# Conditioning matmuls split into two 64-row halves that run in separate row tiles, with a new phase order over the PSUM banks

A Trainium2 kernel in raw Bass, reviewed for correctness before it was run.

## The reference

~~~python
import numpy as np
import jax
import jax.numpy as jnp
def _softmax(x, axis=-1):
    return jax.nn.softmax(x, axis=axis)
def _gelu(x):
    return jax.nn.gelu(x, approximate=True)
def _silu(x):
    return jax.nn.silu(x)
def _sigmoid(x):
    return jax.nn.sigmoid(x)
def _layernorm(x, axis=-1, eps=1e-05):
    m = jnp.mean(x, axis=axis, keepdims=True)
    v = jnp.var(x, axis=axis, keepdims=True)
    return (x - m) / jnp.sqrt(v + eps)
def _scatter_add(tgt, idx, src, axis=0):
    return tgt.at[idx].add(src)
def _segment_sum(src, seg, n):
    return jax.ops.segment_sum(src, seg, n)
kernel_name = 'mk_adaln_ffn_d2_seqx_r8_ae1ce8'
def setup_inputs(seed: int=0):
    np.random.seed(seed)
    _w = jnp.asarray
    def _rec_inputs():
        import jax
        import jax.numpy as jnp
        _rk = jax.random.key(seed)
        x = -0.000125 + 0.9999 * jax.random.normal(jax.random.fold_in(_rk, 1), (64, 32, 512), jnp.float32)
        _lenS = 32 - jax.random.randint(jax.random.fold_in(_rk, 7), (64,), 0, max(1, 32 // 4) + 1, jnp.int32)
        _lenS2 = 32 - jax.random.randint(jax.random.fold_in(_rk, 8), (64,), 0, max(1, 32 // 4) + 1, jnp.int32)
        cond_128 = 0.0061147 + 1.02565 * jax.random.normal(jax.random.fold_in(_rk, 11), (64, 128), jnp.float32)
        fside_S_0 = -0.022604 + 0.987366 * jax.random.normal(jax.random.fold_in(_rk, 12), (32,), jnp.float32)
        return (x, cond_128, fside_S_0)
    x, cond_128, fside_S_0 = _rec_inputs()
    def _L0_cond_setup():
        import jax, jax.numpy as jnp
        import numpy as np
        K = 8
        T = 1.0
        D_EMBD = 128
        IN_C = 32
        OUT_C = 32
        BS = 32
        H = 512
        HID = 128
        key = jax.random.key(seed)
        ks = jax.random.split(key, 10)
        s = lambda fan_in: 1.0 / np.sqrt(fan_in)
        return {'x': jax.random.normal(ks[0], (BS, IN_C, H), dtype=jnp.float32), 'embedding': jax.random.normal(ks[1], (BS, D_EMBD), dtype=jnp.float32), 'W0': jax.random.normal(ks[2], (D_EMBD, HID), dtype=jnp.float32) * s(D_EMBD), 'b0': jnp.zeros((HID,), dtype=jnp.float32), 'W1': jax.random.normal(ks[3], (HID, HID), dtype=jnp.float32) * s(HID), 'b1': jnp.zeros((HID,), dtype=jnp.float32), 'W2': jax.random.normal(ks[4], (HID, K), dtype=jnp.float32) * s(HID), 'b2': jnp.zeros((K,), dtype=jnp.float32), 'weight': jax.random.normal(ks[5], (K, OUT_C, IN_C, 1), dtype=jnp.float32) * s(IN_C), 'bias_k': jax.random.normal(ks[6], (K, OUT_C), dtype=jnp.float32) * 0.1}
    _L0_cond_all = _L0_cond_setup()
    _L0_cond_in = {k: v for k, v in _L0_cond_all.items() if k in ('W0', 'b0', 'W1', 'b1', 'W2', 'b2', 'weight', 'bias_k')}
    del _L0_cond_all
    def _L0_ffn_setup():
        import jax, jax.numpy as jnp
        import numpy as np
        H = 512
        I = 1376
        R = 32
        NLEV = 16
        Q_ZERO = 7.5
        Q_STEP = 0.005
        LR_SCALE = 0.02
        def _qlinear(x, q, scale, A, Bm):
            w = (q.astype(jnp.float32) - Q_ZERO) * (scale * Q_STEP)[:, None]
            y = jnp.einsum('bsh,oh->bso', x, w)
            return y + LR_SCALE * (x @ A @ Bm)
        key = jax.random.key(seed)
        ks = jax.random.split(key, 13)
        B, S = (2, 256)
        inp = {'x': jax.random.normal(ks[0], (B, S, H), jnp.float32), 'gate_q': jax.random.randint(ks[1], (I, H), 0, NLEV, jnp.int32), 'gate_scale': jax.random.uniform(ks[2], (I,), jnp.float32), 'gate_A': jax.random.normal(ks[3], (H, R), jnp.float32), 'gate_B': jax.random.normal(ks[4], (R, I), jnp.float32), 'up_q': jax.random.randint(ks[5], (I, H), 0, NLEV, jnp.int32), 'up_scale': jax.random.uniform(ks[6], (I,), jnp.float32), 'up_A': jax.random.normal(ks[7], (H, R), jnp.float32), 'up_B': jax.random.normal(ks[8], (R, I), jnp.float32), 'down_q': jax.random.randint(ks[9], (H, I), 0, NLEV, jnp.int32), 'down_scale': jax.random.uniform(ks[10], (H,), jnp.float32), 'down_A': jax.random.normal(ks[11], (I, R), jnp.float32), 'down_B': jax.random.normal(ks[12], (R, H), jnp.float32)}
        return inp
    _L0_ffn_all = _L0_ffn_setup()
    _L0_ffn_in = {k: v for k, v in _L0_ffn_all.items() if k in ('gate_q', 'gate_scale', 'gate_A', 'gate_B', 'up_q', 'up_scale', 'up_A', 'up_B', 'down_q', 'down_scale', 'down_A', 'down_B')}
    del _L0_ffn_all
    def _L1_cond_setup():
        import jax, jax.numpy as jnp
        import numpy as np
        from jax import lax
        N, C_IN, L = (32, 32, 512)
        C_OUT, K, GROUPS = (32, 9, 4)
        C_DIM, PAD, STRIDE = (128, 4, 1)
        key = jax.random.key(seed)
        k1, k2, k3, k4, k5 = jax.random.split(key, 5)
        x = jax.random.normal(k1, (N, C_IN, L), dtype=jnp.float32)
        c = jax.random.normal(k2, (N, C_DIM), dtype=jnp.float32)
        weight = jax.random.normal(k3, (C_OUT, C_IN // GROUPS, K), dtype=jnp.float32)
        c_weight = jax.random.normal(k4, (C_OUT, C_DIM), dtype=jnp.float32)
        bias = jax.random.normal(k5, (C_OUT,), dtype=jnp.float32)
        return {'x': x, 'c': c, 'weight': weight, 'c_weight': c_weight, 'bias': bias}
    _L1_cond_all = _L1_cond_setup()
    _L1_cond_in = {k: v for k, v in _L1_cond_all.items() if k in ('weight', 'c_weight')}
    del _L1_cond_all
    def _L1_ffn_setup():
        import jax, jax.numpy as jnp
        import numpy as np
        FP8_MAX = 448.0
        K = 512
        N = 512
        def _compute_scale(t):
            amax = jnp.max(jnp.abs(t))
            return FP8_MAX / jnp.maximum(amax, 1e-12)
        def _quantize_fp8(t, scale):
            return jnp.clip(t * scale, -FP8_MAX, FP8_MAX).astype(jnp.float8_e4m3fn)
        key = jax.random.key(seed)
        kx, kw = jax.random.split(key)
        x = jax.random.normal(kx, (8, 256, K), dtype=jnp.float32)
        weight = jax.random.normal(kw, (K, N), dtype=jnp.float32) * 0.02
        return {'x': x, 'weight': weight}
    _L1_ffn_all = _L1_ffn_setup()
    _L1_ffn_in = {k: v for k, v in _L1_ffn_all.items() if k in ('weight',)}
    del _L1_ffn_all
    return {'x': x, 'cond_128': cond_128, 'fside_S_0': fside_S_0, 'L0_cond_W0': _L0_cond_in['W0'], 'L0_cond_b0': _L0_cond_in['b0'], 'L0_cond_W1': _L0_cond_in['W1'], 'L0_cond_b1': _L0_cond_in['b1'], 'L0_cond_W2': _L0_cond_in['W2'], 'L0_cond_b2': _L0_cond_in['b2'], 'L0_cond_weight': _L0_cond_in['weight'], 'L0_cond_bias_k': _L0_cond_in['bias_k'], 'L0_ffn_gate_q': _L0_ffn_in['gate_q'], 'L0_ffn_gate_scale': _L0_ffn_in['gate_scale'], 'L0_ffn_gate_A': _L0_ffn_in['gate_A'], 'L0_ffn_gate_B': _L0_ffn_in['gate_B'], 'L0_ffn_up_q': _L0_ffn_in['up_q'], 'L0_ffn_up_scale': _L0_ffn_in['up_scale'], 'L0_ffn_up_A': _L0_ffn_in['up_A'], 'L0_ffn_up_B': _L0_ffn_in['up_B'], 'L0_ffn_down_q': _L0_ffn_in['down_q'], 'L0_ffn_down_scale': _L0_ffn_in['down_scale'], 'L0_ffn_down_A': _L0_ffn_in['down_A'], 'L0_ffn_down_B': _L0_ffn_in['down_B'], 'L1_cond_weight': _L1_cond_in['weight'], 'L1_cond_c_weight': _L1_cond_in['c_weight'], 'L1_ffn_weight': _L1_ffn_in['weight']}
def reference(x, cond_128, fside_S_0, L0_cond_W0, L0_cond_b0, L0_cond_W1, L0_cond_b1, L0_cond_W2, L0_cond_b2, L0_cond_weight, L0_cond_bias_k, L0_ffn_gate_q, L0_ffn_gate_scale, L0_ffn_gate_A, L0_ffn_gate_B, L0_ffn_up_q, L0_ffn_up_scale, L0_ffn_up_A, L0_ffn_up_B, L0_ffn_down_q, L0_ffn_down_scale, L0_ffn_down_A, L0_ffn_down_B, L1_cond_weight, L1_cond_c_weight, L1_ffn_weight):
    import jax
    import jax.numpy as jnp
    def _L0_cond_ref(x, embedding, W0, b0, W1, b1, W2, b2, weight, bias_k):
        import jax, jax.numpy as jnp
        import numpy as np
        K = 8
        T = 1.0
        D_EMBD = 128
        IN_C = 32
        OUT_C = 32
        BS = 32
        H = 512
        HID = 128
        h = jax.nn.gelu(embedding @ W0 + b0, approximate=False)
        h = jax.nn.gelu(h @ W1 + b1, approximate=False)
        att = jax.nn.softmax((h @ W2 + b2) / T, axis=-1)
        agg_w = jnp.einsum('bk,koi->boi', att, weight[..., 0])
        agg_b = att @ bias_k
        out = jnp.einsum('boi,bih->boh', agg_w, x) + agg_b[:, :, None]
        return out
    def _L0_ffn_ref(x, gate_q, gate_scale, gate_A, gate_B, up_q, up_scale, up_A, up_B, down_q, down_scale, down_A, down_B):
        import jax, jax.numpy as jnp
        import numpy as np
        H = 512
        I = 1376
        R = 32
        NLEV = 16
        Q_ZERO = 7.5
        Q_STEP = 0.005
        LR_SCALE = 0.02
        def _qlinear(x, q, scale, A, Bm):
            w = (q.astype(jnp.float32) - Q_ZERO) * (scale * Q_STEP)[:, None]
            y = jnp.einsum('bsh,oh->bso', x, w)
            return y + LR_SCALE * (x @ A @ Bm)
        g = _qlinear(x, gate_q, gate_scale, gate_A, gate_B)
        u = _qlinear(x, up_q, up_scale, up_A, up_B)
        h = jax.nn.silu(g) * u
        return _qlinear(h, down_q, down_scale, down_A, down_B)
    def _L1_cond_ref(x, c, weight, c_weight, bias):
        import jax, jax.numpy as jnp
        import numpy as np
        from jax import lax
        N, C_IN, L = (32, 32, 512)
        C_OUT, K, GROUPS = (32, 9, 4)
        C_DIM, PAD, STRIDE = (128, 4, 1)
        out = lax.conv_general_dilated(x, weight, window_strides=(STRIDE,), padding=[(PAD, PAD)], dimension_numbers=('NCH', 'OIH', 'NCH'), feature_group_count=GROUPS)
        ctx = jnp.einsum('nd,od->no', c, c_weight)
        out = out + ctx[:, :, None] + bias[None, :, None]
        return out
    def _L1_ffn_ref(x, weight):
        import jax, jax.numpy as jnp
        import numpy as np
        FP8_MAX = 448.0
        K = 512
        N = 512
        def _compute_scale(t):
            amax = jnp.max(jnp.abs(t))
            return FP8_MAX / jnp.maximum(amax, 1e-12)
        def _quantize_fp8(t, scale):
            return jnp.clip(t * scale, -FP8_MAX, FP8_MAX).astype(jnp.float8_e4m3fn)
        B, S, _ = x.shape
        x2 = x.reshape(-1, K)
        x_scale = _compute_scale(x2)
        w_scale = _compute_scale(weight)
        x_fp8 = _quantize_fp8(x2, x_scale)
        w_fp8 = _quantize_fp8(weight.T, w_scale)
        out = jnp.matmul(x_fp8.astype(jnp.float32), w_fp8.T.astype(jnp.float32))
        out = out * (1.0 / x_scale * (1.0 / w_scale))
        return out.reshape(B, S, N)
    x = x + _L0_ffn_ref(_L0_cond_ref(x, cond_128, L0_cond_W0, L0_cond_b0, L0_cond_W1, L0_cond_b1, L0_cond_W2, L0_cond_b2, L0_cond_weight, L0_cond_bias_k), L0_ffn_gate_q, L0_ffn_gate_scale, L0_ffn_gate_A, L0_ffn_gate_B, L0_ffn_up_q, L0_ffn_up_scale, L0_ffn_up_A, L0_ffn_up_B, L0_ffn_down_q, L0_ffn_down_scale, L0_ffn_down_A, L0_ffn_down_B)
    x = x + _L1_ffn_ref(_L1_cond_ref(x, cond_128, L1_cond_weight, L1_cond_c_weight, fside_S_0), L1_ffn_weight)
    return x
_drawn_inputs = setup_inputs
def setup_inputs(seed=0):
    import zlib
    import numpy as np
    out = dict(_drawn_inputs(seed))
    spreads = {'L0_cond_b0': (0.0, 0.1), 'L0_cond_b1': (0.0, 0.1), 'L0_cond_b2': (0.0, 0.1)}
    factors = {}
    for name, (base, spread) in spreads.items():
        noise = np.random.default_rng([zlib.crc32(name.encode()), seed]).standard_normal(out[name].shape)
        drawn = base * np.exp(spread * noise) if base else spread * noise
        out[name] = jnp.asarray(drawn.astype(out[name].dtype))
    for name, factor in factors.items():
        out[name] = (out[name] * factor).astype(out[name].dtype)
    return out
~~~

## The kernel before

This version passed the check below.

Parts that the change does not touch are left out, as marked.

~~~python
from contextlib import ExitStack
from concourse import mybir
F32 = mybir.dt.float32
F32R = mybir.dt.float32r
BF16 = mybir.dt.bfloat16
I32 = mybir.dt.int32
ACT = mybir.ActivationFunctionType
ALU = mybir.AluOpType
AX_X = mybir.AxisListType.X
P = 128
B, S, H = 64, 32, 512
TOKENS = B * S
I = 1376
R = 32
EXPERTS = 8
TAPS, PAD = 9, 4
CONV_GROUPS = 4
Q_ZERO, Q_STEP, LR_SCALE = 7.5, 0.005, 0.02
FP8_MAX, AMAX_MIN = 448.0, 1e-12
HC = H // P
IC = -(-I // P)
GROUPS = TOKENS // P
GB = P // S
TILE = 512
TILES = TOKENS // TILE
TG = TILE // P
PHASES = H // P
SHIFTS = 3
Q = 2 * GB
CG = S // CONV_GROUPS
STEPS = (1,) + (2,) * (GROUPS // 2 - 1) + (1,)
RING = 8
OUTS = 4
WARM = (4, 2, 1, 6, 1, 2)
LRC = R * I // P
MIX_BANK, BIAS_BANK = 5, 4
FIRST_BANK = (6, 3, 7, MIX_BANK)
EARLY = 6
XT = 4
CONV_AFTER = (3, 3, 2, 8)
CONV_FROM = tuple(sum(CONV_AFTER[:j]) for j in range(TG))
XMAX, WMAX = PHASES * GROUPS, PHASES * GROUPS + 2
W_SPREAD = 5
W_EACH = 3
W_STEPS = 4
ROUND_SCALE, ROUND_MIN = 2.0 ** 20, 1.5 * 2.0 ** 14
COND_WIDTHS = (B, P, P, EXPERTS, 1, 1, EXPERTS)
COND_AT = tuple(sum(COND_WIDTHS[:n]) for n in range(len(COND_WIDTHS)))
COND_COLS = sum(COND_WIDTHS)
OB = P // S
def width(ic):
    return min(P, I - ic * P)
def build(nc, x, cond_pack, cond_w, bias_k, gate_q, up_q, gate_s, up_s,
          lr_a, lr_b, down_q, down_s, down_a, down_b, conv_w, ctx_w, fside, ffn_w,
          batch_mask, ident_in, sel_in, turned, bias_row, lr_b_rows, out):
    with ExitStack() as ctx:
        def sb(name, shape, dt, stack=ctx):
            return stack.enter_context(nc.sbuf_tensor(name, shape, dt))
        def sem(name):
            return ctx.enter_context(nc.semaphore(name))
        ps = ctx.enter_context(nc.psum_tensor("ps", [P, 8, 512], F32))
        x_nat = sb("x_nat", [P, GROUPS, H], F32)
        conv_wt = sb("conv_wt", [P, SHIFTS, 2, P], F32R)
        ctx_rhs = sb("ctx_rhs", [P, GB, S], F32R)
        ctx_pick = sb("ctx_pick", [P, GROUPS], F32R)
        stage = sb("stage", [P, 2, H], F32R)
        diag = sb("diag", [P, P], F32)
        ident = sb("ident", [P, P], F32)
# ... lines 69 to 80 left out
        agg_b = sb("agg_b", [P, TOKENS], F32)
        mix = sb("mix", [P, GROUPS, P], F32)
        a_buf = sb("a_buf", [P, 2, TILE], F32)
        b_buf = sb("b_buf", [P, 2, TILE], F32)
# ... lines 85 to 124 left out
        cond_sb, w0_sb, w1_sb, w2_sb, b0_sb, b1_sb, b2_sb = (
            cond_in_sb[0:rows, COND_AT[n]:COND_AT[n] + COND_WIDTHS[n]]
            for n, rows in enumerate((P, P, P, P, P, P, B)))
        phase2 = ExitStack()
        t_t = sb("t_t", [P, HC, TOKENS], F32, phase2)
# ... lines 130 to 135 left out
        o_buf = sb("o_buf", [P, OUTS, 2 * H], F32, phase2)
        phase2.close()
        xt = [t[:] for t in xt_own] + [
            t[:].rearrange("p c t -> p (c t)")[:, 0:Q * (P + 2)].rearrange("p (q n) -> p q n", q=Q)
            for t in (x1_hi, x1_lo)]
        w_max, w_inv, x_max, x_inv, w_scale, w_round, x_scale, x_round, out_scale, out_inv = (
            small[:, n:n + 1] for n in range(10))
        conv_part = b_buf
        ffn_f = mix[:].rearrange("p g q -> p (g q)")
        ffn_q = agg_b[:, 0:TOKENS // 2].bitcast(BF16)
        w_abs16 = agg_b[:, TOKENS // 2:TOKENS // 2 + H // 2].bitcast(BF16)
        w_m16 = agg_b[:, TOKENS // 2 + H // 2:TOKENS // 2 + H].bitcast(BF16)
        w_plus = agg_b[:, TOKENS // 2 + H:TOKENS // 2 + 2 * H]
        cond_in = sem("cond_in")
        mixw_in = sem("mixw_in")
        sel_w_in = sem("sel_w_in")
        x_in = [sem(f"x_in{t}") for t in range(TILES)]
        lr_in = sem("lr_in")
        lrb_in = sem("lrb_in")
        lrb_stored, lrb_laid = sem("lrb_stored"), sem("lrb_laid")
        scale_in = sem("scale_in")
        down_in = sem("down_in")
        conv_in = sem("conv_in")
        q_in = [sem(f"q_in{n}") for n in range(RING)]
        ffn_in = sem("ffn_in")
        out_done = [sem(f"out_done{n}") for n in range(OUTS)]
        const_set = sem("const_set")
        mix_zero = sem("mix_zero")
        h0_mm, h0_act = sem("h0_mm"), sem("h0_act")
        h1_mm, h1_act = sem("h1_mm"), sem("h1_act")
        logit_mm = sem("logit_mm")
        soft = sem("soft")
        exp_done = sem("exp_done")
        att_tr = sem("att_tr")
        att_ready = sem("att_ready")
        mix_mm = sem("mix_mm")
        mix_ready, mix_saved, mix_rest = sem("mix_ready"), sem("mix_saved"), sem("mix_rest")
        aggb_mm, aggb_ready = sem("aggb_mm"), sem("aggb_ready")
        row_mm, row_ready, row_stored, row_in = sem("row_mm"), sem("row_ready"), sem("row_stored"), sem("row_in")
        ctx_mm, ctx_sum, ctx_full = sem("ctx_mm"), sem("ctx_sum"), sem("ctx_full")
        ctx_hi, ctx_ready = sem("ctx_hi"), sem("ctx_ready")
        q_ready = sem("q_ready")
        scale_ready = sem("scale_ready")
        lra_hi, lra_ready = sem("lra_hi"), sem("lra_ready")
        lrb_hi, lrb_ready = sem("lrb_hi"), sem("lrb_ready")
        down_hi, down_ready = sem("down_hi"), sem("down_ready")
        conv_hi, conv_ready = sem("conv_hi"), sem("conv_ready")
        cond_mm = sem("cond_mm")
        xs_ready = sem("xs_ready")
        x1_hi_ready, x1_lo_ready = sem("x1_hi_ready"), sem("x1_lo_ready")
        p_mm, p_hi_ready, p_lo_ready = sem("p_mm"), sem("p_hi_ready"), sem("p_lo_ready")
        sel_mm, t4_hi_ready, t4_lo_ready = sem("sel_mm"), sem("t4_hi_ready"), sem("t4_lo_ready")
        q_mm, l_mm = sem("q_mm"), sem("l_mm")
        ag_ready, au_ready = sem("ag_ready"), sem("au_ready")
        g_ready, u_ready = sem("g_ready"), sem("u_ready")
        silu_ready, h_ready = sem("silu_ready"), sem("h_ready")
        h_hi_ready, h_lo_ready = sem("h_hi_ready"), sem("h_lo_ready")
        down_mm = sem("down_mm")
        pd_mm, pd_hi_ready, pd_lo_ready = sem("pd_mm"), sem("pd_hi_ready"), sem("pd_lo_ready")
        seld_mm = sem("seld_mm")
        t4d_hi_ready, t4d_lo_ready = sem("t4d_hi_ready"), sem("t4d_lo_ready")
        down_l_mm = sem("down_l_mm")
        yq_ready, y_ready, x2_ready = sem("yq_ready"), sem("y_ready"), sem("x2_ready")
        stage_hi_ready, stage_lo_ready = sem("stage_hi_ready"), sem("stage_lo_ready")
        stored = sem("stored")
        xt_in = [sem(f"xt_in{n}") for n in range(XT)]
        xt_zero = sem("xt_zero")
        conv_mm, part_out, z_ready = sem("conv_mm"), sem("part_out"), sem("z_ready")
        amax_ready = sem("amax_ready")
        wmax, w_diag, w_row_mm, w_steps = sem("wmax"), sem("w_diag"), sem("w_row_mm"), sem("w_steps")
        xmax, x_diag, x_row_mm, x_steps = sem("xmax"), sem("x_diag"), sem("x_row_mm"), sem("x_steps")
        x_scale_ready = sem("x_scale_ready")
        v_ready, m_ready = sem("v_ready"), sem("m_ready")
        w_abs = sem("w_abs")
        wq_step = sem("wq_step")
        wmax_part = sem("wmax_part")
        v_plus_ready = sem("v_plus_ready")
        q_fp8_ready = sem("q_fp8_ready")
        ffn_mm, o_act, o_dve = sem("ffn_mm"), sem("o_act"), sem("o_dve")
        slots = [("gate", ic) if m == 0 else ("up", ic) for ic in range(IC) for m in range(2)]
        slots += [("down", ic) for ic in range(IC)]
        def slot_width(n):
            kind, ic = slots[n]
            return H if kind == "down" else HC * width(ic)
        def slot(n):
            return x_nat[:, GROUPS - RING + n % RING, 0:slot_width(n)].bitcast(I32)
        def slot_dram(n):
            kind, ic = slots[n]
            a = {"gate": gate_q, "up": up_q, "down": down_q}[kind]
            return a[:, H * ic:H * ic + slot_width(n)]
        def slot_weights(n):
            kind, ic = slots[n]
            w = {"gate": gate_w[:], "up": up_w[:], "down": down_w[:].rearrange("p c n -> p (c n)")}[kind]
            return w[:, H * ic:H * ic + slot_width(n)]
        def bank(ic, n):
            return 4 * (ic % 2) + n
        split_buf = [a_buf[:, 1, :], b_buf[:, 1, :], a_buf[:, 0, :], b_buf[:, 0, :]]
        pa = [h_hi[:, IC - 2, :], h_lo[:, IC - 2, :]]
        high_rows, low_rows = (slice(0, 64), slice(64, P)), (slice(64, P), slice(0, 64))
        t4 = [h_hi[:, IC - 1, :], h_lo[:, IC - 1, :]]
        steps = [(sum(STEPS[:n]), k) for n, k in enumerate(STEPS)]
# ... lines 237 to 245 left out
        def wait_evicted(engine, g):
            if fused(g):
                engine.wait_ge(o_act, evicted_before(g + 1, True))
            else:
                engine.wait_ge(o_dve, evicted_before(g + 1, False))
        def wait_o_free(engine, n, g):
# ... lines 252 to 260 left out
        def mix_cells(src, q, b, g0, g1):
            cells = src[q * S:(q + 1) * S, :].rearrange("p (o g b) -> p b g o", g=GROUPS, b=GB)[:, b, g0:g1]
            blocks = mix[b * S:(b + 1) * S, g0:g1, b * S:(b + 1) * S].rearrange("p g (o q) -> p q g o", q=OB)[:, q]
            return blocks, cells
        mix_kept = plain(stage[:, 0, :])
# ... lines 266 to 268 left out
        def _(sp):
# ... lines 270 to 279 left out
            load_slot(0)
            sp.dma_start(x_nat[:, 0:TG, :], x_tile(x, 0)).then_inc(x_in[0], 16)
            for n in range(1, 4):
                load_slot(n)
# ... lines 284 to 291 left out
            sp.wait_ge(lrb_stored, 16)
            for half in range(2):
                sp.dma_start(plain(lr_b4[half * 2 * R:(half + 1) * 2 * R]),
                             lr_b_rows.rearrange("m v r n -> (v r) m n")).then_inc(lrb_laid, 16)
            for n in range(6, RING):
# ... lines 297 to 305 left out
            for n in range(RING, 2 * IC):
                load_slot(n)
            sp.dma_start(x_nat[:, TG:2 * TG, :], x_tile(x, 1)).then_inc(x_in[1], 16)
            for n in range(2 * IC, 3 * IC):
                load_slot(n)
            sp.wait_ge(q_ready, 3 * IC)
            for t in range(2, TILES):
                sp.dma_start(x_nat[:, t * TG:(t + 1) * TG, :], x_tile(x, t)).then_inc(x_in[t], 16)
            def store(g):
                sp.wait_ge(stage_hi_ready, g + 1)
                sp.wait_ge(stage_lo_ready, g + 1)
                sp.dma_start(turned[g].rearrange("m p h -> p m h"), plain(stage[:])).then_inc(stored, 16)
            def load(g):
                sp.wait_ge(stored, 16 * (g + 1))
                if g < XT:
                    sp.wait_ge(q_mm, 2 * TILES * IC)
                    sp.wait_ge(xt_zero, XT)
                else:
                    sp.wait_ge(conv_mm, g - XT + 1)
                sp.dma_start(plain(xt[g % XT][:, :, 1:P + 1]),
                             turned[g].rearrange("m (b c) (k n) -> (c k) (m b) n", b=GB, n=P)
                             ).then_inc(xt_in[g % XT], 16)
            for g in range((TILES - 1) * TG):
                if g == (TILES - 1) * TG - 1:
                    sp.wait_ge(cond_mm, TILES * HC)
                    sp.dma_start(ffn_f, ffn_w).then_inc(ffn_in, 16)
                store(g)
            for g in range(XT):
                load(g)
            for j in range(TG):
                for g in range(CONV_FROM[j] + XT, min(CONV_FROM[j] + CONV_AFTER[j] + XT, GROUPS)):
                    if j == TG - 1 and g == GROUPS - 3:
                        store(GROUPS - 1)
                    load(g)
                if j < TG - 1:
                    store((TILES - 1) * TG + j)
            for n, (g, k) in enumerate(steps):
                for e in range(g, g + k):
                    wait_evicted(sp, e)
                sp.dma_start(out[g * P:(g + k) * P, :].rearrange("(k p) h -> p k h", p=P),
                             o_buf[:, n % OUTS, 0:k * H].rearrange("p (k h) -> p k h", k=k)
                             ).then_inc(out_done[n % OUTS], 16)
            for n in range(OUTS):
                sp.wait_ge(out_done[n], 16 * len(range(n, len(steps), OUTS)))
        @block.tensor
        def _(pe):
            mm = nc.tensor.matmul
            def keep_clock(n):
                for _ in range(n):
                    mm(ps[:, 7, :], warm_ones[:, 0:P], warm_ones[:], start=True, stop=True)
            pe.wait_ge(const_set, 2)
            keep_clock(WARM[0])
            pe.wait_ge(cond_in, 16)
            mm(ps[:, 0, 0:B], w0_sb, cond_sb, start=True, stop=True).then_inc(h0_mm, 1)
            keep_clock(WARM[1])
            pe.wait_ge(h0_act, 1)
            mm(ps[:, 1, 0:B], w1_sb, h0[:], start=True, stop=True).then_inc(h1_mm, 1)
            keep_clock(WARM[2])
            pe.wait_ge(h1_act, 1)
            mm(ps[0:B, 2, 0:EXPERTS], h1[:], w2_sb, start=True, stop=True).then_inc(logit_mm, 1)
            keep_clock(WARM[3])
            pe.wait_ge(soft, 4)
            pe.wait_ge(lr_in, 2 * 16)
            nc.tensor.transpose(ps[0:EXPERTS, 3, 0:B], att[:], ident[0:B, 0:B]).then_inc(att_tr, 1)
            pe.wait_ge(att_ready, 1)
            pe.wait_ge(mixw_in, 2 * 16)
            for o in range(S // OB):
                last = mm(ps[:, MIX_BANK, o * B:(o + 1) * B], cond_w_sb[:, o, :], att_t[:], start=True, stop=True)
            last.then_inc(mix_mm, 1)
            keep_clock(WARM[4])
            pe.wait_ge(att_ready, 2)
            mm(ps[:, BIAS_BANK, :], ones[0:EXPERTS, :], att_bias[:].rearrange("k b s -> k (b s)"),
               start=True, stop=True).then_inc(aggb_mm, 1)
            mm(ps[0:B, 2, 0:S], att_t[:], bias_k_sb[:], start=True, stop=True).then_inc(row_mm, 1)
            def condition(t):
                pe.wait_ge(x_in[t], 16)
                for c in range(HC):
                    to = FIRST_BANK[c] if t == 0 else c
                    if to == MIX_BANK:
                        pe.wait_ge(mix_saved, 1)
                    for g in range(t * TG, (t + 1) * TG):
                        last = mm(ps[:, to, (g % TG) * P:(g % TG + 1) * P], x_nat[:, g, c * P:(c + 1) * P],
                                  mix[:, g, :], start=True, stop=True)
                    last.then_inc(cond_mm, 1)
            def down_repeat(t):
                pe.wait_ge(pd_hi_ready, t + 1)
                pe.wait_ge(pd_lo_ready, t + 1)
                mm(ps[:, 7, :], sel[:], pd[:], start=True, stop=True).then_inc(seld_mm, 1)
            def down_low_rank(t, j):
                if j == 0:
                    pe.wait_ge(t4d_hi_ready, t + 1)
                    pe.wait_ge(t4d_lo_ready, t + 1)
                mm(ps[:, 6 + j % 2, :], t4d[:, j * P:(j + 1) * P], down_b4[:],
                   start=True, stop=True).then_inc(down_l_mm, 1)
            def down(t, j):
                if j == 0:
                    pe.wait_ge(u_ready, t * IC + IC - 1)
                    if t == 0:
                        pe.wait_ge(down_ready, 1)
                if j >= 2:
                    pe.wait_ge(y_ready, t * TG + j - 1)
                for ic in range(IC):
                    k = width(ic)
                    if j == 0:
                        pe.wait_ge(h_lo_ready, t * IC + ic + 1)
                        if t == 0:
                            pe.wait_ge(q_ready, 2 * IC + ic + 1)
                    if j == 1 and ic == 3:
                        down_repeat(t)
                    if j == 1 and ic == 8:
                        down_low_rank(t, 0)
                    for part in (h_hi, h_lo):
                        first, end = ic == 0 and part is h_hi, ic == IC - 1 and part is h_lo
                        if j == 0:
                            low = mm(ps[0:2 * R, 6, :], down_a_w[0:k, ic].rearrange("p m r -> p (m r)"),
                                     part[0:k, ic, :], start=first, stop=end)
                        last = mm(ps[:, 4 + j % 2, :], part[0:k, ic, j * P:(j + 1) * P], down_w[0:k, ic, :],
                                  start=first, stop=end)
                if j == 0:
                    low.then_inc(pd_mm, 1)
                last.then_inc(down_mm, 1)
                if j > 0:
                    down_low_rank(t, j)
            def quantised_chunk(t, ic, m, c):
                if t == 0 and c == 0:
                    pe.wait_ge(q_ready, 2 * ic + m + 1)
                w = (gate_w, up_w)[m]
                k = width(ic)
                for part in (x1_hi, x1_lo):
                    last = mm(ps[0:k, bank(ic, 2 * m), :], w[:, H * ic + c * k:H * ic + (c + 1) * k],
                              part[:, c, :], start=c == 0 and part is x1_hi, stop=c == HC - 1 and part is x1_lo)
                if c == HC - 1:
                    last.then_inc(q_mm, 1)
            def quantised(t, ic, m):
                for c in range(HC):
                    quantised_chunk(t, ic, m, c)
            def low_rank(t, ic, m):
                mm(ps[0:width(ic), bank(ic, 2 * m + 1), :], lr_b4[:, m, ic * P:ic * P + width(ic)], t4[m],
                   start=True, stop=True).then_inc(l_mm, 1)
            def spread(diagonal, to, mm_sem):
                pe.wait_ge(diagonal, 1)
                mm(ps[:, to, 0:P], ones[:], diag[:], start=True, stop=True).then_inc(mm_sem, 1)
            def convolve(g):
                pe.wait_ge(xt_in[g % XT], 16 * (g // XT + 1))
# ... lines 450 to 455 left out
                for b in range(GB):
                    bank_out = ps[:, 2 * (g % 2) + b // 2, :].rearrange("p (b n) -> p b n", b=2)
                    for k in range(SHIFTS):
                        for m in range(2):
                            mm(bank_out[:, b % 2, :], xt[g % XT][:, m * GB + b, k:k + P],
                               conv_wt[:, k].rearrange("p m n -> p (m n)"),
                               start=b % 2 == 0 and k == 0 and m == 0, stop=False)
                    if b % 2 == 1:
                        last = mm(bank_out[:, :, 0:P].rearrange("p b (f o) -> p b f o", f=PHASES),
                                  ctx_pick[:, g:g + 1].to_broadcast([P, P]),
                                  ctx_rhs[:, b - 1:b + 1].unsqueeze(2).to_broadcast([P, 2, PHASES, S]),
                                  start=False, stop=True)
                last.then_inc(conv_mm, 1)
            keep_clock(WARM[5])
            pe.wait_ge(mix_ready, 2)
            condition(0)
            def context():
                pe.wait_ge(conv_in, 4 * 16)
                for m in range(2):
                    last = mm(ps[m * B:(m + 1) * B, 3, 0:S], cond_sb, stage_ctx_w[:], start=True, stop=True)
                last.then_inc(ctx_mm, 1)
            for t in range(TILES):
                if t == 0:
# ... lines 479 to 481 left out
                for c in range(HC):
                    pe.wait_ge(x1_hi_ready, t * HC + c + 1)
                    pe.wait_ge(x1_lo_ready, t * HC + c + 1)
                    for part in (x1_hi, x1_lo):
                        last = mm(ps[:, bank(0, 1), :], lr_a_w[:, c].rearrange("p m v r -> p (m v r)"),
                                  part[:, c, :], start=c == 0 and part is x1_hi,
                                  stop=c == HC - 1 and part is x1_lo)
                    if c == HC - 1:
                        last.then_inc(p_mm, 1)
                    if t == 0:
                        quantised_chunk(0, 0, 0, c)
                        quantised_chunk(0, 0, 1, c)
                        quantised_chunk(0, 1, 0, c)
                if t == 0:
                    quantised(0, 1, 1)
                    context()
                else:
                    quantised(t, 0, 0)
                    quantised(t, 0, 1)
# ... lines 501 to 504 left out
                for m in range(2):
                    mm(ps[:, bank(1, 2 * m + 1), :], sel[:], pa[m], start=True, stop=True).then_inc(sel_mm, 1)
                if t == 0:
                    pe.wait_ge(ag_ready, 1)
# ... lines 509 to 541 left out
            def add_input(g):
                if g >= 8:
                    wait_evicted(pe, g - 8)
                mm(ps[:, g % 8, :], diag[:], x_nat[:, g, :], start=True, stop=False)
            pe.wait_ge(x_scale_ready, 6)
            pe.wait_ge(x2_ready, GROUPS)
            if fused(0):
                add_input(0)
            for n, (g0, k) in enumerate(steps):
                pe.wait_ge(q_fp8_ready, n + 1)
                for g in range(g0, g0 + k):
                    if not fused(g) and g >= 8:
                        wait_evicted(pe, g - 8)
                    for c in range(HC):
                        last = mm(ps[:, g % 8, :], by_chunk(q_fp8[:, n % 2], k)[:, c, (g - g0) * P:(g - g0 + 1) * P],
                                  ffn_q[:, c * H:(c + 1) * H], start=c == 0 and not fused(g), stop=c == HC - 1)
                    last.then_inc(ffn_mm, 1)
                for g in range(g0 + k, min(g0 + k + 2, GROUPS)):
                    if n + 1 < len(steps) and g < steps[n + 1][0] + steps[n + 1][1] and fused(g):
                        add_input(g)
        @block.scalar
        def _(act):
# ... lines 564 to 583 left out
            for q in range(2, OB):
                for b in range(GB):
                    last = activation(*mix_cells(ps[:, MIX_BANK, :], q, b, 0, TG), copy)
            last.then_inc(mix_ready, 1)
            def split_high(t, c):
                act.wait_ge(xs_ready, t * HC + c + 1)
# ... lines 590 to 593 left out
            def x_a_high(t):
                act.wait_ge(p_mm, t + 1)
                for m, rows in enumerate(high_rows):
                    activation(pa[m][rows], ps[rows, bank(0, 1), :], copy, scale=LR_SCALE).then_inc(p_hi_ready, 1)
            act.wait_ge(aggb_mm, 1)
            activation(agg_b[:, 0:TILE], ps[:, BIAS_BANK, :], copy).then_inc(aggb_ready, 1)
            act.wait_ge(mix_ready, 2)
            activation(mix_kept, ps[:, MIX_BANK, :], copy).then_inc(mix_saved, 1)
            split_mixed(0)
            act.wait_ge(sel_w_in, 16)
# ... lines 604 to 634 left out
            def stage_high(g):
                act.wait_ge(x2_ready, g + 1)
                if g > 0:
                    act.wait_ge(stored, 16 * g)
                activation(stage[:, 0, :], x_nat[:, g, :], copy).then_inc(stage_hi_ready, 1)
            def conv_low(g):
                act.wait_ge(conv_mm, g + 1)
# ... lines 642 to 647 left out
            for t in range(TILES):
                if t > 0:
                    x_a_high(t)
                else:
                    act.wait_ge(scale_ready, 2)
                for ic in range(IC):
# ... lines 654 to 677 left out
                    if t == TILES - 1 and W_SPREAD <= ic < W_SPREAD + HC:
                        c = ic - W_SPREAD
                        if c == 0:
                            act.wait_ge(w_steps, 5)
                        else:
                            act.wait_ge(wq_step, (c - 1) * W_STEPS + 1)
                        activation(w_abs16, ffn_f[:, c * H:(c + 1) * H], ACT.Abs,
# ... lines 685 to 725 left out
        def _(pool):
            nc.gpsimd.memset(mix[:], 0.0).then_inc(mix_zero, 1)
            pool.wait_ge(row_ready, 1)
            nc.gpsimd.dma_start(bias_row, row_sb).then_inc(row_stored, 16)
# ... lines 730 to 732 left out
            def stage_low(g):
                pool.wait_ge(stage_hi_ready, g + 1)
                nc.gpsimd.tensor_tensor(stage[:, 1, :], x_nat[:, g, :], plain(stage[:, 0, :]),
                                        ALU.subtract).then_inc(stage_lo_ready, 1)
            for t in range(TILES):
                for ic in range(IC):
# ... lines 739 to 743 left out
                    if ic == 3 and t > 0:
                        stage_low(t * TG - 1)
                for j in range(TG if t + 1 < TILES else TG - 1):
                    n = t * TG + j
                    pool.wait_ge(y_ready, n + 1)
                    nc.gpsimd.tensor_tensor(x_nat[:, n, :], y_buf[:, j % 2, :], x_nat[:, n, :],
                                            ALU.add).then_inc(x2_ready, 1)
                    if j < TG - 1:
                        stage_low(n)
        @block.vector
        def _(dve):
            v = nc.vector
            v.memset(ones[:], 1.0).then_inc(const_set, 1)
            v.memset(warm_ones[:], 1.0).then_inc(const_set, 1)
            dve.wait_ge(cond_in, 16)
            dve.wait_ge(logit_mm, 1)
            v.tensor_tensor(logits[:], ps[0:B, 2, 0:EXPERTS], b2_sb, ALU.add).then_inc(soft, 1)
            dve.wait_ge(soft, 1)
            v.tensor_reduce(stat[:, 0:1], logits[:], AX_X, ALU.max, negate=True).then_inc(soft, 1)
            dve.wait_ge(exp_done, 1)
            v.reciprocal(stat[:, 2:3], stat[:, 1:2]).then_inc(soft, 1)
            dve.wait_ge(soft, 3)
            v.tensor_scalar(att[:], probs[:], stat[:, 2:3], None, ALU.mult).then_inc(soft, 1)
            dve.wait_ge(att_tr, 1)
            v.tensor_copy(att_t[:], ps[0:EXPERTS, 3, 0:B]).then_inc(att_ready, 1)
            dve.wait_ge(att_ready, 1)
            dve.wait_ge(mixw_in, 2 * 16)
            first = TILE // S
            v.tensor_tensor(att_bias[:], att_t[:, 0:first].unsqueeze(2).to_broadcast([EXPERTS, first, S]),
                            bias_k_sb[:].unsqueeze(1).to_broadcast([EXPERTS, first, S]),
                            ALU.mult).then_inc(att_ready, 1)
            dve.wait_ge(lra_hi, 1)
            v.tensor_tensor(lr_a_w[:, :, :, 1, :], stage_lr_a[:], plain(lr_a_w[:, :, :, 0, :]),
                            ALU.subtract).then_inc(lra_ready, 1)
            dve.wait_ge(lrb_hi, 1)
            v.tensor_tensor(lr_b_parts[:, :, 1, :], stage_lr_b[:], plain(lr_b_parts[:, :, 0, :]),
                            ALU.subtract).then_inc(lrb_ready, 1)
            dve.wait_ge(mix_mm, 1)
            dve.wait_ge(mix_zero, 1)
            for q in range(2):
                for b in range(GB):
                    last = v.tensor_copy(*mix_cells(ps[:, MIX_BANK, :], q, b, 0, TG))
            last.then_inc(mix_ready, 1)
            def convert(n):
                dve.wait_ge(q_in[n % RING], 16 * (n // RING + 1))
                v.tensor_scalar(slot_weights(n), slot(n), Q_ZERO, None, ALU.subtract).then_inc(q_ready, 1)
            def split_mixed(t):
                for c in range(HC):
                    dve.wait_ge(cond_mm, t * HC + c + 1)
                    v.tensor_tensor(split_buf[c], ps[:, FIRST_BANK[c] if t == 0 else c, :], agg_b[:, t * TILE:(t + 1) * TILE],
                                    ALU.add).then_inc(xs_ready, 1)
                    if c == 0 and t == 0:
                        convert(2)
                    if c > 0:
                        split_low(t, c - 1)
                split_low(t, HC - 1)
            def split_low(t, c):
                dve.wait_ge(x1_hi_ready, t * HC + c + 1)
                v.tensor_tensor(x1_lo[:, c, :], split_buf[c], plain(x1_hi[:, c, :]),
                                ALU.subtract).then_inc(x1_lo_ready, 1)
            def x_a_low(t):
                for m in range(2):
                    dve.wait_ge(p_hi_ready, 2 * t + m + 1)
                    v.scalar_tensor_tensor(pa[m][low_rows[m]], ps[high_rows[m], bank(0, 1), :], LR_SCALE,
                                           plain(pa[m][high_rows[m]]), ALU.mult, ALU.subtract).then_inc(p_lo_ready, 1)
            dve.wait_ge(row_mm, 1)
            v.tensor_copy(row_sb, ps[0:B, 2, 0:S]).then_inc(row_ready, 1)
            convert(0)
            convert(1)
            dve.wait_ge(aggb_ready, 1)
            split_mixed(0)
            for n in range(3, EARLY):
                convert(n)
            dve.wait_ge(scale_in, 2 * 16)
            v.tensor_scalar(gate_sc[:], gate_sc[:], Q_STEP, None, ALU.mult).then_inc(scale_ready, 1)
            v.tensor_scalar(up_sc[:], up_sc[:], Q_STEP, None, ALU.mult).then_inc(scale_ready, 1)
            x_a_low(0)
            dve.wait_ge(conv_in, 4 * 16)
            dve.wait_ge(ctx_mm, 1)
            v.tensor_tensor(y_buf[:, 0, 0:S], ps[:, 3, 0:S], stage_side[:], ALU.add).then_inc(ctx_sum, 1)
            dve.wait_ge(ctx_sum, 1)
            v.tensor_tensor(y_buf[:, 1, 0:P].rearrange("p (b o) -> p b o", b=GB),
                            y_buf[:, 0, 0:S].unsqueeze(1).to_broadcast([P, GB, S]),
                            stage_mask[:, 0:GB].unsqueeze(2).to_broadcast([P, GB, S]), ALU.mult).then_inc(ctx_full, 1)
            def down_a_low():
                dve.wait_ge(down_hi, 1)
                v.tensor_tensor(down_a_w[:, :, 1, :], stage_down_a[:], plain(down_a_w[:, :, 0, :]), ALU.subtract)
                dve.wait_ge(down_in, 3 * 16)
                v.tensor_scalar(down_sb[:], down_sb[:], Q_STEP, None, ALU.mult)
            def down_b_low():
                dve.wait_ge(down_hi, 2)
                for q in (1, 3):
                    rows = slice(q * S, (q + 1) * S)
                    last = v.tensor_tensor(down_b4[rows, :], stage_down_b[rows, :], plain(down_b4[rows, :]),
                                           ALU.subtract)
                last.then_inc(down_ready, 1)
            def convolution_low():
                dve.wait_ge(conv_hi, 1)
# ... lines 842 to 866 left out
            def diagonal(col, largest, done):
                dve.wait_ge(largest, 1)
                v.tensor_scalar(diag[:], ident[:], amax[:, col:col + 1], None, ALU.mult).then_inc(done, 1)
            def scale_from(row_mm, at, largest, inverse, steps_done):
                dve.wait_ge(row_mm, 1)
                v.tensor_reduce(largest, ps[:, at, 0:P], AX_X, ALU.max).then_inc(steps_done, 1)
                dve.wait_ge(steps_done, 1)
                v.tensor_scalar(largest, largest, AMAX_MIN, None, ALU.max).then_inc(steps_done, 1)
# ... lines 875 to 877 left out
            def weight_max(c):
                dve.wait_ge(ffn_in, 16)
                v.tensor_reduce(amax[:, WMAX + c:WMAX + c + 1], ffn_f[:, c * H:(c + 1) * H], AX_X, ALU.max,
                                apply_absolute_value=True).then_inc(wmax_part, 1)
            def weight_largest():
                dve.wait_ge(wmax_part, HC)
# ... lines 884 to 891 left out
            def round_weight(n):
# ... lines 893 to 901 left out
                elif n % W_STEPS == 2:
                    v.tensor_tensor(w_m16, w_plus, w_m16, ALU.subtract).then_inc(wq_step, 1)
                else:
                    v.tensor_scalar(ffn_q[:, c * H:(c + 1) * H], w_m16, FP8_MAX, -FP8_MAX, ALU.min,
                                    ALU.max).then_inc(wq_step, 1)
            def conv_sum(g):
# ... lines 908 to 915 left out
                v.tensor_reduce(amax[:, PHASES * g:PHASES * (g + 1)], t_t[:, :, g * P:(g + 1) * P], AX_X, ALU.max,
                                apply_absolute_value=True).then_inc(amax_ready, 1)
            for t in range(TILES):
                if t > 0:
# ... lines 920 to 961 left out
                if t == TILES - 1:
                    dve.wait_ge(q_mm, 2 * TILES * IC)
                    for n in range(XT):
                        for at in (0, P + 1):
                            last = v.memset(plain(xt[n][:, :, at:at + 1]), 0.0)
                        last.then_inc(xt_zero, 1)
                down_parts_low(t)
                for j in range(TG):
# ... lines 970 to 984 left out
            dve.wait_ge(y_ready, n + 1)
            v.tensor_tensor(x_nat[:, n, :], y_buf[:, n % 2, :], x_nat[:, n, :], ALU.add).then_inc(x2_ready, 1)
            dve.wait_ge(stage_hi_ready, n + 1)
            v.tensor_tensor(stage[:, 1, :], x_nat[:, n, :], plain(stage[:, 0, :]),
                            ALU.subtract).then_inc(stage_lo_ready, 1)
            for g in range(CONV_FROM[-1], GROUPS):
# ... lines 991 to 1022 left out
            def output(n, g0, k):
                for g in range(g0, g0 + k):
                    wait_o_free(dve, n, g)
                    if not fused(g):
                        dve.wait_ge(ffn_mm, g + 1)
                        v.scalar_tensor_tensor(o_rows(n, g), ps[:, g % 8, :], out_scale, x_nat[:, g, :],
                                               ALU.mult, ALU.add).then_inc(o_dve, 1)
            round_from(0, *steps[0])
# ... lines 1031 to 1039 left out
def kernel(x, cond_128, fside_S_0, L0_cond_W0, L0_cond_b0, L0_cond_W1, L0_cond_b1, L0_cond_W2, L0_cond_b2,
# ... lines 1041 to 1059 left out
    cond_pack = np.zeros((P, COND_COLS), np.float32)
    for at, w in zip(COND_AT, (a(cond_128).T, a(L0_cond_W0), a(L0_cond_W1), a(L0_cond_W2), a(L0_cond_b0)[:, None],
                               a(L0_cond_b1)[:, None], broadcast(L0_cond_b2, B))):
        cond_pack[:w.shape[0], at:at + w.shape[1]] = w
    w = a(L1_cond_weight)
    conv_w = np.zeros((S, PHASES, SHIFTS, PHASES, S), w.dtype)
    for c in range(S):
        same = slice(c // CG * CG, (c // CG + 1) * CG)
        for into in range(PHASES):
            for shift in range(SHIFTS):
# ... lines 1070 to 1077 left out
    arrays = {
# ... lines 1079 to 1085 left out
        "down_a": by_chunk(L0_ffn_down_A), "down_b": np.tile(a(L0_ffn_down_B)[:, order], (4, 1)),
# ... lines 1087 to 1093 left out
    aps = [nc.dram_tensor(k, v.shape, mybir.dt.from_np(v.dtype), kind="ExternalInput").ap()
           for k, v in arrays.items()]
    out = nc.dram_tensor("out", (TOKENS, H), F32, kind="ExternalOutput").ap()
    turned = nc.dram_tensor("turned", (GROUPS, 2, P, H), F32, kind="Internal").ap()
    bias_row = nc.dram_tensor("bias_row", (B, S), F32, kind="Internal").ap()
    lr_b_rows = nc.dram_tensor("lr_b_rows", (2, 2, R, I), F32, kind="Internal").ap()
# ... lines 1100 to 1105 left out
~~~

## The change

Each group's `mix[:, g, :]` is block-diagonal in 32×32 blocks, so a 128-row matmul against it mostly multiplies zeros. The change replaces each one with two 64-row, 64-column matmuls placed in the upper and lower halves of the PE array, so that the pair can overlap. Four phases pair the halves with different chunks, which keeps the two row tiles in different PSUM banks. The semaphores `half_mm` hold back the phase that returns to a bank with the other row tile, and the Vector engine now waits for chunks in pairs.

~~~diff
--- before.py
+++ after.py
@@ -17,8 +17,9 @@
 CONV_GROUPS = 4
 Q_ZERO, Q_STEP, LR_SCALE = 7.5, 0.005, 0.02
 FP8_MAX, AMAX_MIN = 448.0, 1e-12
 HC = H // P
+HALF = P // 2
 IC = -(-I // P)
 GROUPS = TOKENS // P
 GB = P // S
 TILE = 512
@@ -179,9 +180,9 @@
         lra_hi, lra_ready = sem("lra_hi"), sem("lra_ready")
         lrb_hi, lrb_ready = sem("lrb_hi"), sem("lrb_ready")
         down_hi, down_ready = sem("down_hi"), sem("down_ready")
         conv_hi, conv_ready = sem("conv_hi"), sem("conv_ready")
-        cond_mm = sem("cond_mm")
+        half_mm, cond_mm = [sem(f"half_mm{n}") for n in range(2)], sem("cond_mm")
         xs_ready = sem("xs_ready")
         x1_hi_ready, x1_lo_ready = sem("x1_hi_ready"), sem("x1_lo_ready")
         p_mm, p_hi_ready, p_lo_ready = sem("p_mm"), sem("p_hi_ready"), sem("p_lo_ready")
         sel_mm, t4_hi_ready, t4_lo_ready = sem("sel_mm"), sem("t4_hi_ready"), sem("t4_lo_ready")
@@ -378,16 +379,23 @@
                start=True, stop=True).then_inc(aggb_mm, 1)
             mm(ps[0:B, 2, 0:S], att_t[:], bias_k_sb[:], start=True, stop=True).then_inc(row_mm, 1)
             def condition(t):
                 pe.wait_ge(x_in[t], 16)
-                for c in range(HC):
-                    to = FIRST_BANK[c] if t == 0 else c
-                    if to == MIX_BANK:
+                for phase in range(4):
+                    if t == 0 and phase == 1:
                         pe.wait_ge(mix_saved, 1)
+                    if phase >= 2:
+                        pe.wait_ge(half_mm[phase % 2], 2 * (t + 1))
                     for g in range(t * TG, (t + 1) * TG):
-                        last = mm(ps[:, to, (g % TG) * P:(g % TG + 1) * P], x_nat[:, g, c * P:(c + 1) * P],
-                                  mix[:, g, :], start=True, stop=True)
-                    last.then_inc(cond_mm, 1)
+                        for half in range(2):
+                            c = 2 * (phase % 2) + (half + phase // 2) % 2
+                            to = FIRST_BANK[c] if t == 0 else c
+                            rows = slice(half * HALF, (half + 1) * HALF)
+                            at = (g % TG) * P + half * HALF
+                            last = mm(ps[:, to, at:at + HALF], x_nat[rows, g, c * P:(c + 1) * P],
+                                      mix[rows, g, rows], start=True, stop=True)
+                            if g == (t + 1) * TG - 1:
+                                last.then_inc(half_mm[phase] if phase < 2 else cond_mm, 1)
             def down_repeat(t):
                 pe.wait_ge(pd_hi_ready, t + 1)
                 pe.wait_ge(pd_lo_ready, t + 1)
                 mm(ps[:, 7, :], sel[:], pd[:], start=True, stop=True).then_inc(seld_mm, 1)
@@ -788,9 +796,9 @@
                 dve.wait_ge(q_in[n % RING], 16 * (n // RING + 1))
                 v.tensor_scalar(slot_weights(n), slot(n), Q_ZERO, None, ALU.subtract).then_inc(q_ready, 1)
             def split_mixed(t):
                 for c in range(HC):
-                    dve.wait_ge(cond_mm, t * HC + c + 1)
+                    dve.wait_ge(cond_mm, t * HC + c // 2 * 2 + 2)
                     v.tensor_tensor(split_buf[c], ps[:, FIRST_BANK[c] if t == 0 else c, :], agg_b[:, t * TILE:(t + 1) * TILE],
                                     ALU.add).then_inc(xs_ready, 1)
                     if c == 0 and t == 0:
                         convert(2)
~~~

## The check

The check is the build for the chip, then a run in the instruction-level simulator with its race detector on. The run must end, and the outputs must be finite and agree with the reference within bounds. The ways it can end:

A. it passes
B. a data race: two accesses to the same memory (SBUF, PSUM or DRAM) that nothing orders, a PSUM bank conflict among them
C. a semaphore race: a wait that different increments can meet, or an increment or clear that is not ordered with a wait and can change what the wait sees
D. deadlock or hang: instructions wait on each other for ever, whether the build finds the cycle, the simulator stops, or the run times out
E. NaN or inf turns up in an output or on the way
F. wrong values: finite, but they differ from the reference by more than the check allows
G. a read of memory that was never written or still holds another tile's data, or an access out of bounds
H. the build refuses the kernel: no space, an operand or instruction that the hardware rules do not allow, or a check of the builder such as low-precision accumulation
I. the chip stops the program with an error

## The review, before the run

**Coverage and arithmetic.** `c = 2 * (phase % 2) + (half + phase // 2) % 2` gives these (half, c) pairs:
- Phase 0: (0,0) and (1,1).
- Phase 1: (0,2) and (1,3).
- Phase 2: (0,1) and (1,0).
- Phase 3: (0,3) and (1,2).

All eight pairs occur once. `mix` is zeroed by Pool. `mix_cells` fills only `mix[b * S:(b + 1) * S, ..., b * S:(b + 1) * S]`, 32×32 blocks on the diagonal. The quadrants between rows 0–63 and columns 64–127 are therefore zero, and dropping them removes only zero products. The output columns `(g % TG) * P + half * HALF` match the columns of `mix[rows, g, rows]`, and four groups fill 512 columns, one bank.

**Row tiles and banks.** The Trainium skill's PSUM page says that TensorE writes from different row tiles into one bank and quadrant collide unless software orders them.
- Tile 0 uses banks (6, 3, 7, 5). Phase 0 writes 6 and 3, phase 1 writes 7 and 5, phase 2 writes 3 and 6, phase 3 writes 5 and 7.
- Later tiles write 0/1, 2/3, 1/0, 3/2.
- Neighbouring phases never share a bank. A bank changes row tile only from phase 0 to 2 and from 1 to 3, and both are guarded by `pe.wait_ge(half_mm[phase % 2], 2 * (t + 1))`, within one call of `condition`.

**`half_mm` counts.** Only `g == (t + 1) * TG - 1` increments, once per half, so each semaphore gains 2 per tile. The waits ask for 2, 4, 6, 8. The next tile's increments come after this tile's wait on the same engine, so no later increment can satisfy it early.

**`cond_mm` counts.** Phases 2 and 3 add 2 each, so a tile still adds HC = 4. DVE waits `t * HC + c // 2 * 2 + 2`: 4t+2 for chunks 0 and 1, 4t+4 for 2 and 3. At 4t+2 phase 2 is done, and phase 0 finished before it through `half_mm[0]`. SP's `wait_ge(cond_mm, TILES * HC)` still means 16 of 16.

**Least trusted place.** The value 4t+2 is meant to be phase 2's two halves. Phase 3 waits for phase 1, not for phase 2's second half. If row tiles could finish out of program order, phase 3's half-0 increment could stand in for phase 2's half-1 increment. The tensor-engine page of the Trainium skill states that matmuls finish strictly in program order, concurrent tiles included. Seven further matmuls precede phase 3's first increment. The kernel already relies on in-order completion where one `last.then_inc` covers a series of matmuls.

**PE against readers.** While DVE reads banks 6 and 3 (or 0 and 1), PE is in phase 3 on 7 and 5 (or 2 and 3), so they share no bank. `mix_saved` is now awaited before phase 1, the first phase to touch `MIX_BANK`. ACT raises it before `split_mixed(0)` and needs nothing from `condition`, so no cycle forms. `keep_clock` writes bank 7 with the full array, which includes the rows used later, so PE order covers it. The `att` transpose in bank 3 was read before `att_ready`.

**Bank release before later tiles.** The old function had no per-chunk waits for t > 0, so the omitted caller code must already free banks 0–3 before the call. The new bank order is safe under the same guarantee.

**Written-bits.** Every matmul has `start=True, stop=True`. A start clears bits over the bank but not data, and nothing accumulates there. The earlier version also put four starts in one bank.

**Build rules.** Both operands start at partition 0 or 64 with K=64, M=128, N=64, all float32. A start at partition 64 is a legal row position. The kernel already runs float32 matmuls with K=8 and outputs starting at partition 64 without naming a tile. Two more semaphores bring the total to about 127 of the 256 on the core, of which some are reserved.

**Numerics and inputs.** `x_in[t]` is still awaited first. `mix` readiness is unchanged, and the sums lose only exact zeros.

Chances: A 79%, B 6%, C 5%, D 2%, E 1%, F 2%, G 1%, H 3%, I 1%.

Forecast: A

## The result

The version passed the check. It also gave the right result on a Trainium2 chip.

## An earlier try

An earlier version of this change failed with a data race:

~~~text
PsumBankConflict: PSUM bank conflict (core 0): PE WRITE(ps) and the earlier PE WRITE(ps) both use PSUM bank 3, partitions 0-31, and nothing orders them: the earlier instruction is PE instruction #38 and engine PE is only synchronized with PE instructions through #27. PSUM collision: two Tensor Engine matmuls from different row tiles (stationary operands at SBUF partitions 64 and 0, tiling mode 64x128) write the same PSUM bank quadrant (partitions 0-127 and 0-127) without ordering. The PE array runs different row tiles of one tiling mode concurrently; on trn2 this is NRT error 1004 (PSUM_COLLISION) at 4 or more fp32 columns per matmul and silently wrong sums at 1-2 columns. Order the two with a semaphore wait, or put them on different banks. (neuron-cc's scheduler fences such pairs, in a pass concourse does not run; Tile serializes the accesses to each PSUM bank.)
Prior Instruction I-318 :  PE Matmult out=[dt.float32@ps_set+1984:[[4096, 128], [1, 64]]] in=[dt.float32@mix_set+131520:[[2048, 64], [1, 64]], dt.float32@x_nat_set+525952:[[8192, 64], [1, 128]]] start_tensor_calc=True stop_tensor_calc=True tile_size=(64, 128) tile_position=(64, 0) 
[cut]
~~~

From that version to this one:

~~~diff
--- before.py
+++ after.py
@@ -175,19 +175,19 @@
         row_mm, row_ready, row_stored, row_in = sem("row_mm"), sem("row_ready"), sem("row_stored"), sem("row_in")
         ctx_mm, ctx_sum, ctx_full = sem("ctx_mm"), sem("ctx_sum"), sem("ctx_full")
         ctx_hi, ctx_ready = sem("ctx_hi"), sem("ctx_ready")
         q_ready = sem("q_ready")
         scale_ready = sem("scale_ready")
         lra_hi, lra_ready = sem("lra_hi"), sem("lra_ready")
         lrb_hi, lrb_ready = sem("lrb_hi"), sem("lrb_ready")
         down_hi, down_ready = sem("down_hi"), sem("down_ready")
         conv_hi, conv_ready = sem("conv_hi"), sem("conv_ready")
-        cond_mm = sem("cond_mm")
+        half_mm, cond_mm = [sem(f"half_mm{n}") for n in range(2)], sem("cond_mm")
         xs_ready = sem("xs_ready")
         x1_hi_ready, x1_lo_ready = sem("x1_hi_ready"), sem("x1_lo_ready")
         p_mm, p_hi_ready, p_lo_ready = sem("p_mm"), sem("p_hi_ready"), sem("p_lo_ready")
         sel_mm, t4_hi_ready, t4_lo_ready = sem("sel_mm"), sem("t4_hi_ready"), sem("t4_lo_ready")
         q_mm, l_mm = sem("q_mm"), sem("l_mm")
         ag_ready, au_ready = sem("ag_ready"), sem("au_ready")
         g_ready, u_ready = sem("g_ready"), sem("u_ready")
         silu_ready, h_ready = sem("silu_ready"), sem("h_ready")
         h_hi_ready, h_lo_ready = sem("h_hi_ready"), sem("h_lo_ready")
@@ -377,28 +377,30 @@
             pe.wait_ge(att_ready, 2)
             mm(ps[:, BIAS_BANK, :], ones[0:EXPERTS, :], att_bias[:].rearrange("k b s -> k (b s)"),
                start=True, stop=True).then_inc(aggb_mm, 1)
             mm(ps[0:B, 2, 0:S], att_t[:], bias_k_sb[:], start=True, stop=True).then_inc(row_mm, 1)
             def condition(t):
                 pe.wait_ge(x_in[t], 16)
                 for phase in range(4):
                     if t == 0 and phase == 1:
                         pe.wait_ge(mix_saved, 1)
+                    if phase >= 2:
+                        pe.wait_ge(half_mm[phase % 2], 2 * (t + 1))
                     for g in range(t * TG, (t + 1) * TG):
                         for half in range(2):
                             c = 2 * (phase % 2) + (half + phase // 2) % 2
                             to = FIRST_BANK[c] if t == 0 else c
                             rows = slice(half * HALF, (half + 1) * HALF)
                             at = (g % TG) * P + half * HALF
                             last = mm(ps[:, to, at:at + HALF], x_nat[rows, g, c * P:(c + 1) * P],
                                       mix[rows, g, rows], start=True, stop=True)
-                            if phase >= 2 and g == (t + 1) * TG - 1:
-                                last.then_inc(cond_mm, 1)
+                            if g == (t + 1) * TG - 1:
+                                last.then_inc(half_mm[phase] if phase < 2 else cond_mm, 1)
             def down_repeat(t):
                 pe.wait_ge(pd_hi_ready, t + 1)
                 pe.wait_ge(pd_lo_ready, t + 1)
                 mm(ps[:, 7, :], sel[:], pd[:], start=True, stop=True).then_inc(seld_mm, 1)
             def down_low_rank(t, j):
                 if j == 0:
                     pe.wait_ge(t4d_hi_ready, t + 1)
                     pe.wait_ge(t4d_lo_ready, t + 1)
                 mm(ps[:, 6 + j % 2, :], t4d[:, j * P:(j + 1) * P], down_b4[:],
@@ -789,19 +791,19 @@
             for q in range(2):
                 for b in range(GB):
                     last = v.tensor_copy(*mix_cells(ps[:, MIX_BANK, :], q, b, 0, TG))
             last.then_inc(mix_ready, 1)
             def convert(n):
                 dve.wait_ge(q_in[n % RING], 16 * (n // RING + 1))
                 v.tensor_scalar(slot_weights(n), slot(n), Q_ZERO, None, ALU.subtract).then_inc(q_ready, 1)
             def split_mixed(t):
                 for c in range(HC):
-                    dve.wait_ge(cond_mm, t * HC + c + 1)
+                    dve.wait_ge(cond_mm, t * HC + c // 2 * 2 + 2)
                     v.tensor_tensor(split_buf[c], ps[:, FIRST_BANK[c] if t == 0 else c, :], agg_b[:, t * TILE:(t + 1) * TILE],
                                     ALU.add).then_inc(xs_ready, 1)
                     if c == 0 and t == 0:
                         convert(2)
                     if c > 0:
                         split_low(t, c - 1)
                 split_low(t, HC - 1)
             def split_low(t, c):
                 dve.wait_ge(x1_hi_ready, t * HC + c + 1)
~~~

## Which parts matter

Each of these was run through the same check:

- the change without its part at lines 382 to 389 (from `for c in range(HC):`) of the kernel before: passed the check
- the change without its part at lines 792 to 792 (from `dve.wait_ge(cond_mm, t * HC + c + 1)`) of the kernel before: failed with a data race ("PsumBankConflict: PSUM bank conflict (core 0): DVE READ(ps) and the earlier PE WRITE(ps) both use PSUM bank 6, partitions 0-31, and nothing orders them: the earlier instruction is PE instruction #54 and engine DVE is only synchronized with PE instructions through #53. Two engines may not access one 2048-byte PSUM bank within the same 32-partition quadrant at the same time, reads included and whether or not their bytes overlap (here partitions 0-127 on PE and 0-127 on DVE): the bank is one single-ported RAM per partition and the hardware does not arbitrat")

## Why

The change runs each 128-row conditioning matmul as two 64-row matmuls in different row tiles. Three things have to hold.

**Row tiles against PSUM banks.** For tile 0 the phases write banks 6 and 3, then 7 and 5, then 3 and 6, then 5 and 7. Within one call of `condition`, a bank passes from one row tile to the other only between phases 0 and 2 and between phases 1 and 3. `pe.wait_ge(half_mm[phase % 2], 2 * (t + 1))` orders both passes. Each of phases 0 and 1 adds 2 per tile, one per half at the last group, so the wait needs both halves.

The earlier try shows what the wait is for. It had the same phase order without `half_mm` and failed with a PE-against-PE conflict on bank 3.

The message can be counted out. Before `condition(0)` PE issues 16 clock, weight and logit matmuls, the transpose, 8 mix matmuls, 1 clock matmul, the bias matmul, the row matmul and 2 clock matmuls, which makes 30. Phase 0 is then #31 to #38. The printed output offset 1984 is bank 3, column 448: group 3, half 1, the last matmul of phase 0. The later write uses a stationary operand at partition 0, which for bank 3 is half 0 in phase 2.

"Only synchronized … through #27" also fits. #27 is the bias matmul, which ACT awaits through `aggb_mm` before it raises `mix_saved`. Phase 1 lay between the two writes and still did not order them. Program order on PE is not enough between matmuls from different row tiles of one tiling mode that write the same PSUM bank quadrant.

**DVE against the last writer.** In phase 2 half 0 takes chunk 1 (bank 3) and half 1 takes chunk 0 (bank 6). The first `cond_mm` increment therefore comes from the matmul that finishes chunk 1, while DVE reads chunk 0 first. The wait `t * HC + c // 2 * 2 + 2` asks for both.

The run with the old `c + 1` wait failed on exactly this. DVE read bank 6, synchronized through #53 while #54 had written it. By the count above, phase 2 is #47 to #54, so #53 and #54 are its two last-group halves.

The run that put back the old `condition` loop and kept the new DVE wait passed. There the pair wait only delays DVE, because four increments per tile still arrive.

**Values.** Pool zeroes `mix`, and `mix_cells` fills 32×32 blocks on the diagonal. The two 64×64 quadrants that are dropped hold zeros, and all eight (half, chunk) pairs are issued. The pass confirms the output.

**What is not settled.** No run removes only one `half_mm` wait, lowers its count by one, or moves the `mix_saved` wait within the new loop. The earlier try reported a bank 3 conflict; the matching hazard between phases 1 and 3 on banks 7 and 5 rests on the code alone. That phase 3 cannot supply phase 2's `cond_mm` count rests on in-order matmul completion, which the TensorE page of the Trainium skill states. The release of banks 0 to 3 before later tiles is in lines left out, and the passing check covers it.

## On a chip

The version also gave the right result on a Trainium2 chip, so for that run nothing is left open about its values. One run does not show every overlap of the two row tiles; the protection against a collision there is the placing of the two halves in different banks together with the `half_mm` wait in the code, and the PSUM page of the Trainium skill says the hardware neither arbitrates nor stalls such accesses.

## The review in hindsight

The forecast was right. The deciding step was the table of phases, halves and banks, with the conclusion that "A bank changes row tile only from phase 0 to 2 and from 1 to 3, and both are guarded". The earlier try failed at the first of those two passes when the guard was missing. The second decisive step was counting `cond_mm` in pairs and finding that 4t+2 means phase 2 is done; the run with the old wait failed at that point.

The review asked what happens if phase 3 raises `cond_mm` early, and closed it with in-order completion. It did not spell out why the old `c + 1` wait would now fail, namely that half 0 of phase 2 finishes chunk 1 and not chunk 0.

One count is loose. "Seven further matmuls precede phase 3's first increment" holds for phase 3 if the matmul that carries the increment is counted; six matmuls of phase 3 come before that one. Nothing depended on it.

## What to carry to other kernels

When a matmul is split over row tiles, list for every bank quadrant which row tile writes it in each step, and require a semaphore wait or an explicit drain on PE wherever the row tile changes within one tiling mode; PE program order, even with other matmuls in between, did not count as order in the failing run. When the order of production changes, recount each consumer's wait against the increment of the last writer of the bank it reads, not against the number of chunks done. Give a semaphore raised by several concurrent halves a wait for all of them, and check that no later increment can meet that count early.
